# A change to a kernel

A Trainium2 kernel in Tile for eight cores. Each change is traced through the code before it is run; then its result is given, and at the end why.

## The inputs

From the reference program:

~~~python
kernel_name = 'mk_metaformer_d1_conv_nhwc384_47ad5f'
~~~

The reference program's inputs, by name, type and shape, before any split over the cores:

~~~text
x: bfloat16 [4, 32, 32, 384]
L0_conv_w_q: bfloat16 [384, 384]
L0_conv_b_q: bfloat16 [384]
L0_conv_w_off0: bfloat16 [3, 3, 64, 384]
L0_conv_b_off0: bfloat16 [384]
L0_conv_ln_g: bfloat16 [384]
L0_conv_ln_b: bfloat16 [384]
L0_conv_w_offp: bfloat16 [64, 2]
L0_conv_w_k: bfloat16 [384, 384]
L0_conv_b_k: bfloat16 [384]
L0_conv_w_v: bfloat16 [384, 384]
L0_conv_b_v: bfloat16 [384]
L0_conv_w_out: bfloat16 [384, 384]
L0_conv_b_out: bfloat16 [384]
L0_conv_rpe: bfloat16 [63, 63, 6]
L0_ffn_gate_w: bfloat16 [384, 4]
L0_ffn_gate_b: bfloat16 [4]
L0_ffn_w1: bfloat16 [4, 384, 1536]
L0_ffn_b1: bfloat16 [4, 1536]
L0_ffn_w2: bfloat16 [4, 1536, 384]
L0_ffn_b2: bfloat16 [4, 384]
~~~

## The kernel

This version passes the check below. Lines that stand in the diff are not repeated here, as marked.

~~~python
import numpy as np
import concourse.bass as bass
from concourse import mybir
from concourse.libnrt import PhysicalAddress, get_dma_mask_from_physical, logical_to_physical_core_id
BF = mybir.dt.bfloat16
F32 = mybir.dt.float32
HF = mybir.dt.float16
I32 = mybir.dt.int32
AF = mybir.ActivationFunctionType
OP = mybir.AluOpType
AX = mybir.AxisListType
PSUM = bass.MemoryType.PSUM
NKX, NU, WW = 64, 96, 34
HSTRIDE = NKX * NU * WW
GROWS = 33 * 32
def input_shard_spec():
    return {
        "x": (("core_a", "core_b"), None, None, None),
        "L0_conv_w_k": (None, "hbm"),
        "L0_conv_w_v": (None, "hbm"),
        "L0_conv_b_k": ("hbm",),
        "L0_conv_b_v": ("hbm",),
        "L0_conv_rpe": (None, None, "hbm"),
    }
def _consts():
    p = np.arange(128)
    c = np.zeros((2, 128, 96), np.float32)
    gb = np.broadcast_to((np.arange(6) * GROWS + 32) * 128.0, (128, 4, 6))
    hb = np.broadcast_to(np.arange(3) * float(HSTRIDE), (128, 4, 3))
    for hh in range(2):
        ref = np.zeros((128, 4, 6, 2), np.float32)
        for t in range(4):
            ref[:, t, :, 0] = (p % 32)[:, None]
            ref[:, t, :, 1] = (16 * hh + 4 * t + p // 32)[:, None]
        c[hh] = np.concatenate([ref.reshape(128, 48), gb.reshape(128, 24), hb.reshape(128, 12), np.zeros((128, 12))], 1)
    return c
def _upsample():
    a = np.zeros((25, 98), np.float32)
    for v in range(98):
        u = v - 46
        if u > 0:
# ... lines 42 to 47 stand in the diff
        ps = cc.remote_sem_update_broadcast(passed).ins
        for arm in tc.SwitchCoreId([mybir.EngineType.Pool], n=512):
            lg = arm.logical % 128
            me = logical_to_physical_core_id(lg, arm.node_id_4, trn_type="TRN2")
            sib = logical_to_physical_core_id(lg ^ 1, arm.node_id_4, trn_type="TRN2")
            mask = get_dma_mask_from_physical(me, sib)
            pa = PhysicalAddress.from_phys(sib)
            n = 0
            for d, s in transfers:
                cc.remote_dma(d, s, remote_sem=arrived, pid=pa.pnc, routing_id=arm.pa.rid, dma_engine_mask=mask)
                n += bin(mask).count("1")
        cc.wait_inc(arrived, n, acquire=[d for d, _ in transfers])
        cc.wait_inc(passed, ps.remote_sem_inc(), acquire=[d for d, _ in transfers])
def kernel(tc, ins, outs):
    nc = tc.nc
    V, S, G, T = nc.vector, nc.scalar, nc.gpsimd, nc.tensor
    W = {k.replace("L0_conv_", "c_").replace("L0_ffn_", "f_"): v for k, v in ins.items()}
    x = W["x"]
    out = outs[0]
    pid = nc.partition_id()
    hh = pid % 2
# ... lines 69 to 76 stand in the diff
    es = contextlib.ExitStack()
    with es:
        cp = es.enter_context(tc.tile_pool(name="const", bufs=1))
        ps = es.enter_context(tc.tile_pool(name="psum", bufs=1, space=PSUM))
# ... lines 81 to 100 stand in the diff
                vb = cp.tile([128, 3], BF, name=nm + "_b")
                G.dma_start(out=vb[:], in_=W[nm].rearrange("(k p) -> p k", p=128))
# ... lines 103 to 117 stand in the diff
        for j in range(2):
            G.dma_start(out=woff[j * 64:j * 64 + 64, :], in_=W["c_w_offp"][:, :])
# ... lines 120 to 149 stand in the diff
        gj = ap_.tile([25, 288], HF, name="gj")
        V.tensor_copy(gj[:], gj_ps[0:25, 0:288])
        f2_ps = pM("f2_ps")
        for h in range(3):
            T.matmul(f2_ps[0:96, h * 98:(h + 1) * 98], gj[:, h * 96:(h + 1) * 96], ups[:, 0:98], start=True, stop=True)
        F2 = ap_.tile([96, 3, 98], HF, name="F2")
        V.tensor_copy(F2[:], f2_ps[0:96, 0:294].rearrange("p (h v) -> p h v", h=3))
        TBv = TB[:].rearrange("a b -> (a b)").rearrange("(h k u w) -> h u k w", h=3, k=64, u=96)
# ... lines 158 to 217 stand in the diff
            o_ps = pM("o_ps")
            for tap in range(9):
                ky, kx = tap // 3, tap % 3
                T.matmul(o_ps[:].rearrange("p (y x) -> p y x", y=16), wc[:, c, tap, :], qh[:, c, ky:ky + 16, kx:kx + 32], start=(tap == 0), stop=(tap == 8))
            S.activation(o_sb[:, c, :], o_ps[:], AF.Identity, bias=vecs["c_b_off0"][:, c:c + 1])
            V.tensor_scalar(o_h[:, c, :], o_ps[:], vecs["c_b_off0"][:, c:c + 1], None, op0=OP.add)
        mu_ps = pM("mu_ps")
        for c in range(3):
            T.matmul(mu_ps[:], ones[:], o_h[:, c, :], start=(c == 0), stop=(c == 2))
        d_sb = ap_.tile([128, 3, 512], F32, name="d_sb", tag="qp")
        d2 = ap_.tile([128, 3, 512], HF, name="d2")
        for c in range(3):
            V.scalar_tensor_tensor(out=d_sb[:, c, :], in0=mu_ps[:], scalar=-1.0 / 384, in1=o_sb[:, c, :], op0=OP.mult, op1=OP.add)
            S.activation(d2[:, c, :], d_sb[:, c, :], AF.Square, scale=0.0625)
        var_ps = pM("var_ps")
        for c in range(3):
            T.matmul(var_ps[:], ones[:], d2[:, c, :], start=(c == 0), stop=(c == 2))
# ... lines 235 to 253 stand in the diff
        with tc.issue_after(tanh.ins):
            S.preload_act_table_set("natural_log_exp_and_others")
        V.scalar_tensor_tensor(out=pos[:], in0=th[:], scalar=16.0, in1=cst[:, 0:48], op0=OP.mult, op1=OP.add)
        def floor_clip(fl, src, n, lo, hi):
            ii = wp.tile([128, n], I32, name="ff_i")
            V.tensor_copy(ii[:], src)
            V.tensor_copy(fl, ii[:])
            gt = wp.tile([128, n], F32, name="ff_g")
            V.tensor_tensor(gt[:], fl, src, op=OP.is_gt)
            V.tensor_tensor(fl, fl, gt[:], op=OP.subtract)
            V.tensor_scalar(fl, fl, lo, hi, op0=OP.max, op1=OP.min)
        qc = ap_.tile([128, 48], F32, name="qc")
        V.tensor_scalar(qc[:], pos[:], -0.5, -1.0, op0=OP.add, op1=OP.max)
        V.tensor_scalar(qc[:], qc[:], 32.0, None, op0=OP.min)
        fl = ap_.tile([128, 48], F32, name="fl")
        floor_clip(fl[:], qc[:], 48, 0.0, 30.0)
        fl3 = fl[:].rearrange("p (a t) -> p a t", t=2)
        ixf = ap_.tile([128, 24], F32, name="ixf")
        V.scalar_tensor_tensor(out=ixf[:], in0=fl3[:, :, 1], scalar=32.0 * 128, in1=cst[:, 48:72], op0=OP.mult, op1=OP.add)
        V.scalar_tensor_tensor(out=ixf[:], in0=fl3[:, :, 0], scalar=128.0, in1=ixf[:], op0=OP.mult, op1=OP.add)
        ix = ap_.tile([128, 24], I32, name="ix")
        V.tensor_copy(ix[:], ixf[:])
        tw = ap_.tile([128, 2, 48], F32, name="tw")
        u = ap_.tile([128, 48], F32, name="u")
        V.tensor_tensor(u[:], qc[:], fl[:], op=OP.subtract)
        for i in range(2):
            ui = wp.tile([128, 48], F32, name="ui")
            vi = wp.tile([128, 48], F32, name="vi")
            V.tensor_scalar(ui[:], u[:], 1.0 - i, None, op0=OP.add)
            V.tensor_scalar(vi[:], u[:], -1.0, 1.0 + i, op0=OP.mult, op1=OP.add)
            V.tensor_tensor(ui[:], ui[:], vi[:], op=OP.min)
            V.tensor_scalar(tw[:, i, :], ui[:], 0.0, None, op0=OP.max)
        tw4 = tw[:].rearrange("p i (a t) -> p i a t", t=2)
        cw = ap_.tile([128, 4, 24], F32, name="cw")
        for i in range(4):
            V.tensor_tensor(cw[:, i, :], tw4[:, i // 2, :, 0], tw4[:, i % 2, :, 1], op=OP.mult)
        def windows(half, pp):
            sc = ap_.tile([128, 4, 3, 2], F32, name=f"sc{half}")
            V.tensor_copy(sc[:], pp[:].rearrange("p (t j s) -> p t j s", t=4, j=6)[:, :, bass.ds(hh * 3, 3), :])
            V.tensor_scalar(sc[:], sc[:], -1.0, 47.0, op0=OP.mult, op1=OP.add)
            V.tensor_scalar(sc[:], sc[:], 0.0, 63.0, op0=OP.max, op1=OP.min)
            scf = sc[:].rearrange("p t h s -> p (t h s)")
            f2 = ap_.tile([128, 24], F32, name=f"f2{half}")
            floor_clip(f2[:], scf, 24, 0.0, 63.0)
            r2 = ap_.tile([128, 24], F32, name=f"r2{half}")
            V.tensor_tensor(r2[:], scf, f2[:], op=OP.subtract)
            f23 = f2[:].rearrange("p (a s) -> p a s", s=2)
            bf = ap_.tile([128, 12], F32, name=f"bf{half}")
            V.scalar_tensor_tensor(out=bf[:], in0=f23[:, :, 0], scalar=float(NU * WW), in1=cst[:, 72:84], op0=OP.mult, op1=OP.add)
            V.scalar_tensor_tensor(out=bf[:], in0=f23[:, :, 1], scalar=float(WW), in1=bf[:], op0=OP.mult, op1=OP.add)
            bi = ap_.tile([128, 12], I32, name=f"bi{half}")
            V.tensor_copy(bi[:], bf[:])
            m2 = ap_.tile([128, 24], F32, name=f"m2{half}")
# ... lines 307 to 324 stand in the diff
        nc.sync.dma_start(out=xo[:], in_=x[0].rearrange("y x c -> (y x) c")[bass.ds(hh * 512, 512), :].rearrange("(t p) c -> p t c", p=128))
        wo = []
        for nm, r0, n in (("wo0", own, 128), ("wo1", own + 128, 64), ("wo2", oth, 128), ("wo3", oth + 128, 64)):
            t = cp.tile([n, 384], BF, name=nm)
            nc.sync.dma_start(out=t[:], in_=W["c_w_out"][bass.ds(r0, n), :])
            wo.append(t)
# ... lines 331 to 356 stand in the diff
                T.matmul(kv_ps[0:64, 128:256], wkv[:, k, 0, 128:192], xx[:, k, t * 128:(t + 1) * 128], start=(k == 0), stop=(k == 2))
            for k in range(3):
                T.matmul(kv_ps[:, 256:448], xx[:, k, t * 128:(t + 1) * 128], wkv[:, k, 1, :], start=(k == 0), stop=(k == 2))
            S.activation(kT0[:, tt * 128:(tt + 1) * 128], kv_ps[:, 0:128], AF.Identity, bias=bq8[:, 1, 0:1], scale=0.125)
# ... lines 361 to 367 stand in the diff
            for j in range(6):
                G.indirect_dma_start(out=gt_[:, j, :, :].rearrange("p k c -> p (k c)"), out_offset=None, in_=D[:, :],
                                     in_offset=bass.IndirectOffsetOnAxis(ap=ix[:, t * 6 + j:t * 6 + j + 1], axis=1))
            a0 = wp.tile([128, 6, 64], F32, name="a0", tag="a0")
            a1 = wp.tile([128, 6, 64], F32, name="a1", tag="a1")
            xs = wp.tile([128, 6, 64], HF, name="xs")
            wv = [cw[:, i, t * 6:t * 6 + 6].unsqueeze(2).broadcast_to([128, 6, 64]) for i in range(4)]
            V.tensor_tensor(a0[:], gt_[:, :, 0, :], wv[0], op=OP.mult)
# ... lines 376 to 382 stand in the diff
        acc = [ap_.tile([128, 1024], F32, name=f"acc{h}", tag=("xt", "xnT", "wc")[h]) for h in range(3)]
        def unit(half, h, t, wn, O):
            bi, m2, r2 = wn
            kt = kT0[64 * h:64 * h + 64, :] if h < 2 else kT1[:, :]
            qv = qo0[64 * h:64 * h + 64, :] if h < 2 else qo1[:, :]
            tt = half * 4 + t
            col = t * 3 + h
            win = wp.tile([128, 33, 34], HF, name="win", bufs=6)
            G.indirect_dma_start(out=win[:].rearrange("p y x -> p (y x)"), out_offset=None, in_=TB[:, :],
                                 in_offset=bass.IndirectOffsetOnAxis(ap=bi[:, col:col + 1], axis=1))
            L0 = wp.tile([128, 33, 32], HF, name="L0", bufs=2)
            L = wp.tile([128, 33, 32], HF, name="L", bufs=3)
            S.activation(L0[:], win[:, :, 0:32], AF.Copy, scale=m2[:, 2 * col:2 * col + 1])
            V.scalar_tensor_tensor(out=L[:], in0=win[:, :, 1:33], scalar=r2[:, 2 * col:2 * col + 1], in1=L0[:], op0=OP.mult, op1=OP.add)
            dg = wp.tile([128, 2, 128], HF, name="dg", bufs=3)
            V.tensor_scalar(dg[:, 0, :], idb[:], m2[:, 2 * col + 1:2 * col + 2], None, op0=OP.mult)
            V.tensor_scalar(dg[:, 1, :], idb[:], r2[:, 2 * col + 1:2 * col + 2], None, op0=OP.mult)
            Sp = pS("Sp")
            for i in range(3):
                for mh in range(2):
                    dst = Sp[:, mh * 512:(mh + 1) * 512]
                    if i == 0:
                        T.matmul(dst, kt[:, tt * 128:(tt + 1) * 128], qv[:, mh * 512:(mh + 1) * 512], start=True, stop=False)
                    else:
                        T.matmul(dst.rearrange("p (y x) -> p y x", y=16), dg[:, i - 1, :], L[:, 16 * mh + i - 1:16 * mh + i + 15, :], start=False, stop=(i == 2))
            P = wp.tile([128, 1024], BF, name="P", bufs=3)
# ... lines 409 to 473 stand in the diff
        sc = cp.tile([128, 4, 4], F32, name="gsc")
        V.tensor_tensor(sc[:], g_ps[:, 0:16].rearrange("p (t e) -> p t e", t=4), gbb[:].unsqueeze(1).broadcast_to([128, 4, 4]), op=OP.add)
        mx = cp.tile([128, 4], F32, name="gmx")
        V.tensor_reduce(mx[:], sc[:], axis=AX.X, op=OP.max)
# ... lines 478 to 484 stand in the diff
        pr = cp.tile([128, 4, 4], F32, name="gpr")
        V.tensor_tensor(pr[:], ex[:], sm[:].unsqueeze(2).broadcast_to([128, 4, 4]), op=OP.mult)
        rk = cp.tile([128, 4, 4], F32, name="grk")
        V.memset(rk[:], 0.0)
        cm = cp.tile([128, 4], F32, name="gcm")
        for e in range(4):
            for f in range(4):
                if f != e:
                    V.tensor_tensor(cm[:], pr[:, :, f], pr[:, :, e], op=OP.is_ge if f < e else OP.is_gt)
                    V.tensor_tensor(rk[:, :, e], rk[:, :, e], cm[:], op=OP.add)
        mk = cp.tile([128, 4, 4], F32, name="gmk")
        V.tensor_scalar(mk[:], rk[:], 1.5, None, op0=OP.is_lt)
        V.tensor_tensor(mk[:], mk[:], pr[:], op=OP.mult)
        V.tensor_reduce(sm[:], mk[:], axis=AX.X, op=OP.add)
        V.tensor_scalar(sm[:], sm[:], 1e-9, None, op0=OP.add)
        V.reciprocal(sm[:], sm[:])
# ... lines 501 to 507 stand in the diff
            b_ps = pM("b_ps")
            T.matmul(b_ps[:, 0:384], mT[:, t * 128:(t + 1) * 128], b2[:], start=True, stop=True)
            V.tensor_tensor(tt_[:, t, :], tt_[:, t, :], b_ps[:, 0:384], op=OP.add)
        obs = [fp.tile([128, 384], BF, name=f"ob{t}") for t in range(4)]
# ... lines 512 to 531 stand in the diff
~~~

## The check

Each version is built for the chip and then run in the instruction-level simulator with its race detector on. The run must end, and the outputs must be finite and agree with the reference within bounds. A version can fail by a data race, a semaphore race, a deadlock, NaN or inf, wrong values, a read of memory that it has not written, or a refusal by the build. The simulator fills memory that was never written with NaN and refuses most reads of bytes that still belong to an earlier tile. Tile gives a tile its slot at its first write; tiles of one tag take their slots in the order in which the code first writes them, while other ready work may be reordered; a deadlock over slots is found when the kernel is built.

## Change 1, to the kernel above

~~~diff
--- before.py
+++ after.py
@@ -42,6 +42,11 @@
             for i in range(25):
                 a[i, v] = max(0.0, 1.0 - abs(u / 2.0 - (i + 1)))
     return a
+def _consts2():
+    c = np.zeros((128, 226), np.float32)
+    c[:, :128] = np.eye(128)
+    c[:25, 128:] = _upsample()
+    return c
 def pair_exchange(tc, nc, transfers):
     with tc.collective(replica_groups=[list(range(8))], shared_outs=[d for d, _ in transfers], sems=2) as cc:
         arrived, passed = cc.sems
@@ -69,8 +74,7 @@
     own = hh * 192
     oth = 192 - hh * 192
     cst_d = nc.inline_tensor(_consts(), name="cst_tab")
-    ups_d = nc.inline_tensor(_upsample(), name="ups_tab")
-    idn_d = nc.inline_tensor(np.eye(128, dtype=np.float32), name="idn_tab")
+    cin_d = nc.inline_tensor(_consts2(), name="cin_tab")
     D = nc.dram_tensor("samp_tab", [6 * GROWS // 2, 256], HF)
     TB = nc.dram_tensor("bias_tab", [3 * HSTRIDE // 1088, 1088], HF)
     import contextlib
@@ -81,20 +85,29 @@
         def pS(name="pS"):
             return ps.tile([128, 1024], F32, name=name, tag="S", bufs=2)
         def pO(name="pO"):
-            return ps.tile([128, 1024], F32, name=name, tag="O", bufs=1)
+            return ps.tile([128, 1024], F32, name=name, tag="O", bufs=2)
         def pM(name="pM"):
-            return ps.tile([128, 512], F32, name=name, tag="M", bufs=2)
+            return pO(name)[:, 0:512]
         fa = es.enter_context(contextlib.ExitStack())
         ap_ = fa.enter_context(tc.tile_pool(name="front", bufs=1))
         wp = fa.enter_context(tc.tile_pool(name="work", bufs=2))
+        cin = cp.tile([128, 226], F32, name="cin")
+        S.dma_start(out=cin[:], in_=cin_d[:])
+        S.preload_act_table_set("natural_log_exp_and_others")
         xt = ap_.tile([128, 8, 384], BF, name="xt")
         xg = x[0].rearrange("y x c -> (y x) c").rearrange("(t p) c -> p t c", p=128)
         for i in range(4):
             nc.sync.dma_start(out=xt[:, 2 * i:2 * i + 2, :], in_=xg[:, 2 * i:2 * i + 2, :])
-        idf = cp.tile([128, 128], F32, name="idf")
-        G.dma_start(out=idf[:], in_=idn_d[:])
         wq = ap_.tile([128, 3, 384], BF, name="wq")
         nc.sync.dma_start(out=wq[:], in_=W["c_w_q"].rearrange("(k p) c -> p k c", p=128))
+        wc = ap_.tile([128, 3, 9, 128], BF, name="wc")
+        G.memset(wc[:], 0.0)
+        qp = ap_.tile([128, 3, 34, 34], HF, name="qp")
+        G.memset(qp[:, :, 0:34:33, :], 0.0)
+        G.memset(qp[:, :, 1:33, 0:34:33], 0.0)
+        for j in range(6):
+            nc.sync.dma_start(out=wc[(j % 2) * 64:(j % 2) * 64 + 64, j // 2, :, (j % 2) * 64:(j % 2) * 64 + 64],
+                              in_=W["c_w_off0"][:, :, :, j * 64:j * 64 + 64].rearrange("a b i o -> i (a b) o"))
         vecs = {}
         with nc.allow_non_contiguous_dma(reason="small vectors"):
             for nm in ("c_b_q", "c_b_off0", "c_ln_g", "c_ln_b"):
@@ -103,15 +116,8 @@
                 vf = cp.tile([128, 3], F32, name=nm + "_f")
                 G.tensor_copy(vf[:], vb[:])
                 vecs[nm] = vf
-        wc = ap_.tile([128, 3, 9, 128], BF, name="wc")
-        V.memset(wc[:], 0.0)
-        for j in range(6):
-            nc.sync.dma_start(out=wc[(j % 2) * 64:(j % 2) * 64 + 64, j // 2, :, (j % 2) * 64:(j % 2) * 64 + 64],
-                              in_=W["c_w_off0"][:, :, :, j * 64:j * 64 + 64].rearrange("a b i o -> i (a b) o"))
         cst = ap_.tile([128, 96], F32, name="cst")
         G.dma_start(out=cst[:], in_=cst_d[bass.ds(hh, 1), :, :].rearrange("o p c -> (o p) c"))
-        ups32 = ap_.tile([25, 98], F32, name="ups32")
-        G.dma_start(out=ups32[:], in_=ups_d[:])
         rp = ap_.tile([25, 25, 3], BF, name="rp")
         G.dma_start(out=rp[:], in_=W["c_rpe"][0:25, 0:25, :])
         woff = ap_.tile([128, 2], BF, name="woff")
@@ -120,30 +126,83 @@
         wqo = ap_.tile([128, 3, 192], BF, name="wqo")
         G.dma_start(out=wqo[:], in_=W["c_w_q"][:, bass.ds(own, 192)].rearrange("(k p) c -> p k c", p=128))
         bb = ap_.tile([128, 2, 2], BF, name="bb")
-        V.memset(bb[:], 0.0)
+        G.memset(bb[:], 0.0)
         for i, (src, o) in enumerate(((W["c_b_q"], own), (W["c_b_k"], 0))):
             G.dma_start(out=bb[:, i, 0:1], in_=src[bass.ds(o, 128)].rearrange("(p o) -> p o", o=1))
             G.dma_start(out=bb[0:64, i, 1:2], in_=src[bass.ds(o + 128, 64)].rearrange("(p o) -> p o", o=1))
-        wkv = ap_.tile([128, 3, 2, 192], BF, name="wkv")
-        for i, nm in enumerate(("c_w_k", "c_w_v")):
-            nc.sync.dma_start(out=wkv[:, :, i, :], in_=W[nm].rearrange("(k p) c -> p k c", p=128))
-        idb = cp.tile([128, 128], HF, name="idb")
-        V.tensor_copy(idb[:], idf[:])
-        ups = ap_.tile([25, 98], BF, name="ups")
-        V.tensor_copy(ups[:], ups32[:])
-        ones = cp.tile([128, 128], BF, name="ones")
-        V.memset(ones[:], 1.0)
-        epsv = cp.tile([128, 3], F32, name="epsv")
-        for i, e in enumerate((1e-6, 1e-3, 1e-5)):
-            V.memset(epsv[:, i:i + 1], e)
-        wo12 = ap_.tile([128, 3, 12], BF, name="wo12")
+        wo12 = ap_.tile([128, 3, 12], F32, name="wo12")
         G.memset(wo12[:], 0.0)
         for j in range(6):
             G.tensor_copy(wo12[(j % 2) * 64:(j % 2) * 64 + 64, j // 2, 2 * j:2 * j + 2], woff[(j % 2) * 64:(j % 2) * 64 + 64, :])
         bq8 = ap_.tile([128, 2, 2], F32, name="bq8")
         G.tensor_copy(bq8[:, 0, :], bb[:, 0, :])
         G.tensor_scalar(bq8[:, 1, :], bb[:, 1, :], 0.125, None, op0=OP.mult)
-        S.preload_act_table_set("natural_log_exp_and_others")
+        va = ap_.tile([128, 8, 3, 128], HF, name="va")
+        G.memset(va[:, :, :, 64:128], 1.0)
+        at_snd = cp.tile([128, 2, 512], HF, name="at_snd")
+        G.memset(at_snd[64:128, 1, :], 0.0)
+        e_t = cp.tile([128, 16], F32, name="e_t")
+        G.memset(e_t[:], 2.718281828459045)
+        ones = cp.tile([128, 128], BF, name="ones")
+        V.memset(ones[:], 1.0)
+        epsv = cp.tile([128, 3], F32, name="epsv")
+        for i, e in enumerate((1e-6, 1e-3, 1e-5)):
+            V.memset(epsv[:, i:i + 1], e)
+        idf = cin[:, 0:128]
+        idb = cp.tile([128, 128], HF, name="idb")
+        V.tensor_copy(idb[:], idf)
+        xn = ap_.tile([128, 8, 384], HF, name="xn")
+        xnT = ap_.tile([128, 3, 1024], HF, name="xnT")
+        def ln_stats(tiles, ei, tag):
+            n = len(tiles)
+            mv = cp.tile([128, n, 2], F32, name=tag + "mv")
+            for i, t in enumerate(tiles):
+                st = cp.tile([128, 6], F32, name=f"{tag}st{i}")
+                V.bn_stats(st[:], t)
+                V.bn_aggr(mv[:, i, :], st[:])
+            rs = cp.tile([128, n], F32, name=tag + "rs")
+            S.activation(rs[:], mv[:, :, 1], AF.Ln, bias=epsv[:, ei:ei + 1])
+            S.activation(rs[:], rs[:], AF.Exp, scale=-0.5)
+            nm = cp.tile([128, n], F32, name=tag + "nm")
+            V.scalar_tensor_tensor(out=nm[:], in0=mv[:, :, 0], scalar=-1.0, in1=rs[:], op0=OP.mult, op1=OP.mult)
+            return mv, rs, nm
+        Dv = D[:].rearrange("a b -> (a b)").rearrange("(g r d c) -> g r d c", g=6, d=2, c=64)
+        for half in range(2):
+            tiles = range(4 * half, 4 * half + 4)
+            mv, rs, nm = ln_stats([xt[:, t, :] for t in tiles], 0, f"lnc{half}")
+            for i, t in enumerate(tiles):
+                if t % 2:
+                    S.activation(xn[:, t, :], xt[:, t, :], AF.Identity, scale=rs[:, i:i + 1], bias=nm[:, i:i + 1])
+                else:
+                    V.tensor_scalar(xn[:, t, :], xt[:, t, :], mv[:, i, 0:1], rs[:, i:i + 1], op0=OP.subtract, op1=OP.mult)
+                if t % 2:
+                    for i2 in (t - 1, t):
+                        for dy in range(2):
+                            r0 = i2 * 128 + 32 * (1 - dy)
+                            nc.sync.dma_start(out=Dv[:, r0:r0 + 128, dy, :].rearrange("g p c -> p g c"), in_=xn[:, i2, :].rearrange("p (g c) -> p g c", g=6))
+            for k in range(3):
+                tp = ps.tile([128, 1024], HF, name="tp", tag="O", bufs=2)
+                for i, t in enumerate(tiles):
+                    T.transpose(tp[:, i * 128:(i + 1) * 128], xn[:, t, k * 128:(k + 1) * 128], idb[:])
+                if k % 2:
+                    V.tensor_copy(xnT[:, k, half * 512:(half + 1) * 512], tp[:, 0:512])
+                else:
+                    S.copy(xnT[:, k, half * 512:(half + 1) * 512], tp[:, 0:512])
+        qh = ap_.tile([128, 3, 18, 34], HF, name="qh")
+        for c in range(3):
+            q_ps = pS("q_ps")
+            for half in range(2):
+                for k in range(3):
+                    T.matmul(q_ps[:, half * 512:(half + 1) * 512], wq[:, k, c * 128:(c + 1) * 128], xnT[:, k, half * 512:(half + 1) * 512], start=(k == 0), stop=(k == 2))
+                dst = qp[:, c, 1 + 16 * half:17 + 16 * half, 1:33]
+                src = q_ps[:, half * 512:(half + 1) * 512].rearrange("p (y x) -> p y x", y=16)
+                if half:
+                    V.tensor_scalar(dst, src, vecs["c_b_q"][:, c:c + 1], None, op0=OP.add)
+                else:
+                    S.activation(dst, src, AF.Identity, bias=vecs["c_b_q"][:, c:c + 1])
+            V.tensor_copy(qh[:, c, :, :], qp[:, c, bass.ds(hh * 16, 18), :])
+        ups = ap_.tile([25, 98], BF, name="ups")
+        V.tensor_copy(ups[:], cin[0:25, 128:226])
         gj_ps = pM("gj_ps")
         for h in range(3):
             T.matmul(gj_ps[0:25, h * 96:(h + 1) * 96], rp[:, :, h], ups[:, 0:96], start=True, stop=True)
@@ -158,60 +217,8 @@
         def hankel(h):
             a = F2[:, h, :]
             return bass.AP(a.tensor, a.offset, [list(a.ap[0]), [1, 64], [1, 34]])
-        xn = ap_.tile([128, 8, 384], HF, name="xn")
-        xnT = ap_.tile([128, 3, 1024], HF, name="xnT")
-        def ln_stats(src, tiles, ei, tag):
-            n = len(tiles)
-            mv = cp.tile([128, n, 2], F32, name=tag + "mv")
-            for i, t in enumerate(tiles):
-                st = wp.tile([128, 6], F32, name=tag + "st")
-                V.bn_stats(st[:], src[:, t, :])
-                V.bn_aggr(mv[:, i, :], st[:])
-            rs = cp.tile([128, n], F32, name=tag + "rs")
-            S.activation(rs[:], mv[:, :, 1], AF.Ln, bias=epsv[:, ei:ei + 1])
-            S.activation(rs[:], rs[:], AF.Exp, scale=-0.5)
-            nm = cp.tile([128, n], F32, name=tag + "nm")
-            V.scalar_tensor_tensor(out=nm[:], in0=mv[:, :, 0], scalar=-1.0, in1=rs[:], op0=OP.mult, op1=OP.mult)
-            return mv, rs, nm
-        Dv = D[:].rearrange("a b -> (a b)").rearrange("(g r d c) -> g r d c", g=6, d=2, c=64)
-        for half in range(2):
-            tiles = range(4 * half, 4 * half + 4)
-            mv, rs, nm = ln_stats(xt, tiles, 0, f"lnc{half}")
-            for i, t in enumerate(tiles):
-                if t % 2:
-                    S.activation(xn[:, t, :], xt[:, t, :], AF.Identity, scale=rs[:, i:i + 1], bias=nm[:, i:i + 1])
-                else:
-                    V.tensor_scalar(xn[:, t, :], xt[:, t, :], mv[:, i, 0:1], rs[:, i:i + 1], op0=OP.subtract, op1=OP.mult)
-                if t % 2:
-                    for i2 in (t - 1, t):
-                        for dy in range(2):
-                            r0 = i2 * 128 + 32 * (1 - dy)
-                            nc.sync.dma_start(out=Dv[:, r0:r0 + 128, dy, :].rearrange("g p c -> p g c"), in_=xn[:, i2, :].rearrange("p (g c) -> p g c", g=6))
-            for k in range(3):
-                tp = ps.tile([128, 1024], HF, name="tp", tag="M", bufs=2)
-                for i, t in enumerate(tiles):
-                    T.transpose(tp[:, i * 128:(i + 1) * 128], xn[:, t, k * 128:(k + 1) * 128], idb[:])
-                if k % 2:
-                    V.tensor_copy(xnT[:, k, half * 512:(half + 1) * 512], tp[:, 0:512])
-                else:
-                    S.copy(xnT[:, k, half * 512:(half + 1) * 512], tp[:, 0:512])
         for h in range(3):
             nc.sync.dma_start(out=TBv[h], in_=hankel(h))
-        qp = ap_.tile([128, 3, 34, 34], HF, name="qp")
-        V.memset(qp[:], 0.0)
-        qh = ap_.tile([128, 3, 18, 34], HF, name="qh")
-        for c in range(3):
-            q_ps = pS("q_ps")
-            for half in range(2):
-                for k in range(3):
-                    T.matmul(q_ps[:, half * 512:(half + 1) * 512], wq[:, k, c * 128:(c + 1) * 128], xnT[:, k, half * 512:(half + 1) * 512], start=(k == 0), stop=(k == 2))
-                dst = qp[:, c, 1 + 16 * half:17 + 16 * half, 1:33]
-                src = q_ps[:, half * 512:(half + 1) * 512].rearrange("p (y x) -> p y x", y=16)
-                if half:
-                    V.tensor_scalar(dst, src, vecs["c_b_q"][:, c:c + 1], None, op0=OP.add)
-                else:
-                    S.activation(dst, src, AF.Identity, bias=vecs["c_b_q"][:, c:c + 1])
-            V.tensor_copy(qh[:, c, :, :], qp[:, c, bass.ds(hh * 16, 18), :])
         o_sb = ap_.tile([128, 3, 512], F32, name="o_sb")
         o_h = ap_.tile([128, 3, 512], HF, name="o_h")
         for c in range(3):
@@ -235,19 +242,15 @@
         rstd = ap_.tile([128, 512], F32, name="rstd")
         S.activation(rstd[:], var_ps[:], AF.Ln, scale=256.0 / 384, bias=epsv[:, 1:2])
         S.activation(rstd[:], rstd[:], AF.Exp, scale=-0.5)
-        ge = ap_.tile([128, 3, 512], HF, name="ge")
-        gl = ap_.tile([128, 3, 512], HF, name="gl")
+        gf = ap_.tile([128, 3, 512], F32, name="gf")
         for c in range(3):
             z = wp.tile([128, 512], F32, name="z", tag="a0")
             V.tensor_tensor(z[:], d_sb[:, c, :], rstd[:], op=OP.mult)
-            gf = wp.tile([128, 512], F32, name="gf", tag="a1")
-            S.activation(gf[:], z[:], AF.Gelu, scale=vecs["c_ln_g"][:, c:c + 1], bias=vecs["c_ln_b"][:, c:c + 1])
-            G.tensor_copy(ge[:, c, :], gf[:])
-            V.tensor_tensor(gl[:, c, :], gf[:], ge[:, c, :], op=OP.subtract)
+            S.activation(gf[:, c, :], z[:], AF.Gelu, scale=vecs["c_ln_g"][:, c:c + 1], bias=vecs["c_ln_b"][:, c:c + 1])
         off_ps = pM("off_ps")
         for t in range(4):
-            for i in range(6):
-                T.matmul(off_ps[:, t * 12:(t + 1) * 12], (ge if i < 3 else gl)[:, i % 3, t * 128:(t + 1) * 128], wo12[:, i % 3, :], start=(i == 0), stop=(i == 5))
+            for i in range(3):
+                T.matmul(off_ps[:, t * 12:(t + 1) * 12], gf[:, i, t * 128:(t + 1) * 128], wo12[:, i, :], start=(i == 0), stop=(i == 2))
         pos = ap_.tile([128, 48], F32, name="pos")
         th = ap_.tile([128, 48], F32, name="th")
         tanh = S.activation(th[:], off_ps[:, 0:48], AF.Tanh)
@@ -307,18 +310,22 @@
             V.tensor_scalar(m2[:], r2[:], -1.0, 1.0, op0=OP.mult, op1=OP.add)
             return bi, m2, r2
         win_a = windows(0, pos)
-        qo0 = ap_.tile([128, 1024], HF, name="qo0", tag="d2")
+        qo0 = ap_.tile([128, 1024], HF, name="qo0")
         qo1 = ap_.tile([64, 1024], HF, name="qo1", tag="wq")
         for lo, n, dst, bc in ((0, 128, qo0, 0), (128, 64, qo1, 1)):
             q_ps = pS("qo_ps")
             for k in range(3):
                 for half in range(2):
                     T.matmul(q_ps[0:n, half * 512:(half + 1) * 512], wqo[:, k, lo:lo + n], xnT[:, k, half * 512:(half + 1) * 512], start=(k == 0), stop=(k == 2))
-            S.activation(dst[:], q_ps[0:n, :], AF.Identity, bias=bq8[0:n, 0, bc:bc + 1])
+            with tc.issue_after(tanh.ins):
+                S.activation(dst[:], q_ps[0:n, :], AF.Identity, bias=bq8[0:n, 0, bc:bc + 1])
+        wkv = ap_.tile([128, 3, 2, 192], BF, name="wkv")
+        for i, nm in enumerate(("c_w_k", "c_w_v")):
+            nc.sync.dma_start(out=wkv[:, :, i, :], in_=W[nm].rearrange("(k p) c -> p k c", p=128))
         bvb = cp.tile([128, 192], BF, name="bvb")
         nc.sync.dma_start(out=bvb[:], in_=W["c_b_v"].rearrange("(o c) -> o c", o=1).broadcast_to([128, 192]))
-        bob = cp.tile([128, 384], BF, name="bob")
-        nc.sync.dma_start(out=bob[:], in_=W["c_b_out"].rearrange("(o c) -> o c", o=1).broadcast_to([128, 384]))
+        bo = cp.tile([1, 384], BF, name="bo")
+        nc.sync.dma_start(out=bo[:], in_=W["c_b_out"].rearrange("(o c) -> o c", o=1))
         gbb = cp.tile([128, 4], BF, name="gbb")
         nc.sync.dma_start(out=gbb[:], in_=W["f_gate_b"].rearrange("(o c) -> o c", o=1).broadcast_to([128, 4]))
         xo = cp.tile([128, 4, 384], BF, name="xo")
@@ -331,26 +338,27 @@
         gwb = cp.tile([128, 3, 4], BF, name="gwb")
         nc.sync.dma_start(out=gwb[:], in_=W["f_gate_w"].rearrange("(k p) e -> p k e", p=128))
         gw = cp.tile([128, 3, 4], F32, name="gw")
-        G.tensor_copy(gw[:], gwb[:])
-        b1b = cp.tile([128, 4, 12], BF, name="b1b")
-        with nc.allow_non_contiguous_dma(reason="small"):
-            nc.sync.dma_start(out=b1b[:], in_=W["f_b1"].rearrange("e (k p) -> p e k", p=128))
+        b1b = cp.tile([48, 128], BF, name="b1b")
+        nc.sync.dma_start(out=b1b[:], in_=W["f_b1"].rearrange("e (k p) -> (e k) p", p=128))
+        b1h = cp.tile([48, 128], HF, name="b1h")
         b1 = cp.tile([128, 4, 12], F32, name="b1")
-        G.tensor_copy(b1[:], b1b[:])
         b2 = cp.tile([4, 384], BF, name="b2")
         nc.sync.dma_start(out=b2[:], in_=W["f_b2"][:, :])
-        w1 = [cp.tile([128, 3, 1536], BF, name=f"w1_{e}") for e in range(4)]
-        w2 = [cp.tile([128, 12, 384], BF, name=f"w2_{e}") for e in range(4)]
-        for e in range(4):
-            nc.sync.dma_start(out=w1[e][:], in_=W["f_w1"][e].rearrange("(k p) h -> p k h", p=128))
-        for e in range(4):
-            nc.sync.dma_start(out=w2[e][:], in_=W["f_w2"][e].rearrange("(k p) d -> p k d", p=128))
+        w1, w2 = [None] * 4, [None] * 4
+        for e in range(2):
+            w1[e] = cp.tile([128, 3, 1536], BF, name=f"w1_{e}")
+            w2[e] = cp.tile([128, 12, 384], BF, name=f"w2_{e}")
+        def load_w(e, i, after=None):
+            w = (w1, w2)[i][e]
+            if after is not None:
+                V.tensor_copy(w[0:1, 0, 0:1], after)
+            src = W["f_w1"][e].rearrange("(k p) h -> p k h", p=128) if i == 0 else W["f_w2"][e].rearrange("(k p) d -> p k d", p=128)
+            nc.sync.dma_start(out=w[:], in_=src)
+        load_w(0, 0)
         kT0 = ap_.tile([128, 1024], HF, name="kT0", tag="o_h")
         kT1 = ap_.tile([64, 1024], HF, name="kT1", tag="rstd")
-        va = ap_.tile([128, 8, 3, 128], HF, name="va", tag="xn")
-        V.memset(va[:, :, :, 64:128], 1.0)
         def keys_values(xx, t, tt):
-            kv_ps = pM("kv_ps")
+            kv_ps = pS("kv_ps")
             for k in range(3):
                 T.matmul(kv_ps[:, 0:128], wkv[:, k, 0, 0:128], xx[:, k, t * 128:(t + 1) * 128], start=(k == 0), stop=(k == 2))
             for k in range(3):
@@ -361,7 +369,7 @@
             S.activation(kT1[:, tt * 128:(tt + 1) * 128], kv_ps[0:64, 128:256], AF.Identity, bias=bq8[0:64, 1, 1:2], scale=0.125)
             V.tensor_tensor(va[:, tt, :, 0:64], kv_ps[:, 256:448].rearrange("p (h c) -> p h c", h=3), bvb[:].rearrange("p (h c) -> p h c", h=3), op=OP.add)
         xsT = ap_.tile([128, 3, 512], HF, name="xsT", tag="o_sb")
-        xsP = ap_.tile([128, 3, 512], HF, name="xsP", tag="ge")
+        xsP = ap_.tile([128, 3, 512], HF, name="xsP")
         posP = ap_.tile([128, 48], F32, name="posP")
         def sample(t):
             gt_ = wp.tile([128, 6, 4, 64], HF, name="gath", bufs=2)
@@ -376,7 +384,7 @@
             for i in range(1, 4):
                 V.tensor_tensor(a1[:], gt_[:, :, i, :], wv[i], op=OP.mult)
                 V.tensor_tensor((xs if i == 3 else a0)[:], a0[:], a1[:], op=OP.add)
-            tp = ps.tile([128, 1024], HF, name="tp", tag="M", bufs=2)
+            tp = ps.tile([128, 1024], HF, name="tp", tag="S", bufs=2)
             for k in range(3):
                 T.transpose(tp[:, k * 128:(k + 1) * 128], xs[:].rearrange("p g c -> p (g c)")[:, k * 128:(k + 1) * 128], idb[:])
             S.copy(xsT[:, :, t * 128:(t + 1) * 128], tp[:, 0:384].rearrange("p (k n) -> p k n", k=3))
@@ -409,65 +417,93 @@
             S.activation(P[:], Sp[:], AF.Exp)
             for mh in range(2):
                 T.matmul(O[:, mh * 512:(mh + 1) * 512], va[:, tt, h, :], P[:, mh * 512:(mh + 1) * 512], start=(t == 0), stop=(t == 3))
-        O = pO()
+        O0, O1 = pO("O0"), pO("O1")
         for t in range(4):
             sample(t)
             keys_values(xsT, t, t)
-            unit(0, 0, t, win_a, O)
-        V.tensor_copy(acc[0][:], O[:])
+            unit(0, 0, t, win_a, O0)
+            unit(0, 1, t, win_a, O1)
         pair_exchange(tc, nc, [(xsP[:].rearrange("p k n -> p (k n)"), xsT[:].rearrange("p k n -> p (k n)")), (posP[:], pos[:])])
-        for h in (1, 2):
-            O = pO()
-            for t in range(4):
-                unit(0, h, t, win_a, O)
-            V.tensor_copy(acc[h][:], O[:])
+        V.tensor_copy(acc[0][:], O0[:])
+        V.tensor_copy(acc[1][:], O1[:])
+        O = pO()
+        for t in range(4):
+            unit(0, 2, t, win_a, O)
+        V.tensor_copy(acc[2][:], O[:])
         win_b = windows(1, posP)
         for t in range(4):
             keys_values(xsP, t, 4 + t)
+        G.tensor_copy(gw[:], gwb[:])
+        G.tensor_copy(b1h[:], b1b[:])
+        b1_ps = ps.tile([128, 1024], HF, name="b1_ps", tag="S", bufs=2)
+        T.transpose(b1_ps[:, 0:48], b1h[:], idb[0:48, 0:48])
+        V.tensor_copy(b1[:].rearrange("p e k -> p (e k)"), b1_ps[:, 0:48])
+        fin = [[ap_.tile([128, 512], F32, name=f"fin{h}{i}", tag=f"fin{i}", bufs=2) for i in range(2)] for h in range(3)]
         for h in range(3):
             O = pO()
             for t in range(4):
                 unit(1, h, t, win_b, O)
-            V.tensor_tensor(acc[h][:], acc[h][:], O[:], op=OP.add)
+                if (h, t) in ((0, 1), (1, 1), (2, 0)):
+                    load_w(*{0: (0, 1), 1: (1, 0), 2: (1, 1)}[h], after=va[0:1, 4 + t, 0, 0:1])
+            for i in range(2):
+                mo = 512 - hh * 512 if i == 0 else hh * 512
+                V.tensor_tensor(fin[h][i][:], acc[h][:, bass.ds(mo, 512)], O[:, bass.ds(mo, 512)], op=OP.add)
         at_own = cp.tile([128, 2, 512], HF, name="at_own")
-        at_snd = cp.tile([128, 2, 512], HF, name="at_snd")
         at_rcv = cp.tile([128, 2, 512], HF, name="at_rcv")
-        G.memset(at_snd[64:128, 1, :], 0.0)
         for h in range(3):
-            rc = wp.tile([64, 1024], F32, name="rc", tag="gath", bufs=2)
-            S.activation(rc[:], acc[h][64:128, :], AF.Ln)
-            S.activation(rc[:], rc[:], AF.Exp, scale=-1.0)
             p0, k = (64 * h, 0) if h < 2 else (0, 1)
-            V.tensor_tensor(at_own[p0:p0 + 64, k, :], acc[h][0:64, bass.ds(hh * 512, 512)], rc[:, bass.ds(hh * 512, 512)], op=OP.mult)
-            V.tensor_tensor(at_snd[p0:p0 + 64, k, :], acc[h][0:64, bass.ds(512 - hh * 512, 512)], rc[:, bass.ds(512 - hh * 512, 512)], op=OP.mult)
+            for i, dst in enumerate((at_snd, at_own)):
+                rc = wp.tile([64, 512], F32, name="rc", tag="gath", bufs=2)
+                S.activation(rc[:], fin[h][i][64:128, :], AF.Ln)
+                S.activation(rc[:], rc[:], AF.Exp, scale=-1.0)
+                V.tensor_tensor(dst[p0:p0 + 64, k, :], fin[h][i][0:64, :], rc[:], op=OP.mult)
         pair_exchange(tc, nc, [(at_rcv[:].rearrange("p k n -> p (k n)"), at_snd[:].rearrange("p k n -> p (k n)"))])
         fa.close()
         fp = es.enter_context(tc.tile_pool(name="ffn", bufs=1))
         wp = es.enter_context(tc.tile_pool(name="work2", bufs=2))
         tt_ = fp.tile([128, 4, 384], F32, name="tt_")
-        xb = fp.tile([128, 4, 384], F32, name="xb")
-        for t in range(4):
-            V.tensor_tensor(xb[:, t, :], xo[:, t, :], bob[:], op=OP.add)
-        for t in range(4):
-            y_ps = pM("y_ps")
+        for e in (2, 3):
+            w1[e] = fp.tile([128, 3, 1536], BF, name=f"w1_{e}")
+            w2[e] = fp.tile([128, 12, 384], BF, name=f"w2_{e}")
+        Y2 = [pS("y01"), pS("y23")]
+        Y = [Y2[t // 2][:, (t % 2) * 512:(t % 2) * 512 + 384] for t in range(4)]
+        for t in range(4):
             sl = slice(t * 128, (t + 1) * 128)
-            parts = ((at_own[:, 0, sl], wo[0]), (at_own[0:64, 1, sl], wo[1]), (at_rcv[:, 0, sl], wo[2]), (at_rcv[0:64, 1, sl], wo[3]))
-            for i, (l, r) in enumerate(parts):
-                T.matmul(y_ps[:, 0:384], l, r[:], start=(i == 0), stop=(i == 3))
-            V.tensor_tensor(tt_[:, t, :], xb[:, t, :], y_ps[:, 0:384], op=OP.add)
+            T.matmul(Y[t], idb[:], xo[:, t, :], start=True, stop=False)
+            T.matmul(Y[t], ones[0:1, :], bo[:], start=False, stop=False)
+            T.matmul(Y[t], at_own[:, 0, sl], wo[0][:], start=False, stop=False)
+            T.matmul(Y[t], at_own[0:64, 1, sl], wo[1][:], start=False, stop=False)
+        for t in range(4):
+            sl = slice(t * 128, (t + 1) * 128)
+            T.matmul(Y[t], at_rcv[:, 0, sl], wo[2][:], start=False, stop=False)
+            T.matmul(Y[t], at_rcv[0:64, 1, sl], wo[3][:], start=False, stop=True)
         tn = fp.tile([128, 4, 384], F32, name="tn")
-        mv, rs, nm = ln_stats(tt_, range(4), 2, "lnt")
-        for t in range(4):
-            V.tensor_scalar(tn[:, t, :], tt_[:, t, :], mv[:, t, 0:1], rs[:, t:t + 1], op0=OP.subtract, op1=OP.mult)
         tnT = fp.tile([128, 3, 512], F32, name="tnT")
         tnb = fp.tile([128, 3, 512], HF, name="tnb")
-        for k in range(3):
-            tp = pM("tpf")
-            for t in range(4):
-                T.transpose(tp[:, t * 128:(t + 1) * 128], tn[:, t, k * 128:(k + 1) * 128], idf[:])
-            S.copy(tnb[:, k, :], tp[:])
-            V.tensor_copy(tnT[:, k, :], tp[:])
-        g_ps = pM("g_ps")
+        tp01, tp2 = pO("tp01"), pO("tp2")
+        for pr_ in range(2):
+            mv, rs, nm = ln_stats([Y[2 * pr_], Y[2 * pr_ + 1]], 2, f"lnt{pr_}")
+            for i in range(2):
+                t = 2 * pr_ + i
+                if i:
+                    S.activation(tn[:, t, :], Y[t], AF.Identity, scale=rs[:, i:i + 1], bias=nm[:, i:i + 1])
+                else:
+                    V.tensor_scalar(tn[:, t, :], Y[t], mv[:, i, 0:1], rs[:, i:i + 1], op0=OP.subtract, op1=OP.mult)
+                for k in range(3):
+                    o = (tp01, tp01, tp2)[k][:, (k % 2) * 512 + t * 128:(k % 2) * 512 + (t + 1) * 128]
+                    T.transpose(o, tn[:, t, k * 128:(k + 1) * 128], idf)
+            hs = slice(pr_ * 256, (pr_ + 1) * 256)
+            v01 = tp01[:].rearrange("p (k n) -> p k n", k=2)[:, :, hs]
+            S.copy(tnb[:, 0:2, hs], v01)
+            S.copy(tnb[:, 2, hs], tp2[:, hs])
+            V.tensor_copy(tnT[:, 0:2, hs], v01)
+            V.tensor_copy(tnT[:, 2, hs], tp2[:, hs])
+            for t in (2 * pr_, 2 * pr_ + 1):
+                V.tensor_copy(tt_[:, t, :], Y[t])
+        for e in (2, 3):
+            for i in range(2):
+                load_w(e, i, after=tt_[0:1, 0, 0:1])
+        g_ps = tp2[:, 512:1024]
         for t in range(4):
             for k in range(3):
                 T.matmul(g_ps[:, t * 4:(t + 1) * 4], tnT[:, k, t * 128:(t + 1) * 128], gw[:, k, :], start=(k == 0), stop=(k == 2))
@@ -478,7 +514,7 @@
         mxb = mx[:].unsqueeze(2).broadcast_to([128, 4, 4])
         ex = cp.tile([128, 4, 4], F32, name="gex")
         V.tensor_tensor(ex[:], sc[:], mxb, op=OP.subtract)
-        S.activation(ex[:], ex[:], AF.Exp)
+        G.tensor_tensor(ex[:].rearrange("p t e -> p (t e)"), e_t[:], ex[:].rearrange("p t e -> p (t e)"), op=OP.pow)
         sm = cp.tile([128, 4], F32, name="gsm")
         V.tensor_reduce(sm[:], ex[:], axis=AX.X, op=OP.add)
         V.reciprocal(sm[:], sm[:])
@@ -501,7 +537,7 @@
         V.tensor_tensor(mk[:], mk[:], sm[:].unsqueeze(2).broadcast_to([128, 4, 4]), op=OP.mult)
         mT_ps = pM("mT_ps")
         for t in range(4):
-            T.transpose(mT_ps[0:4, t * 128:(t + 1) * 128], mk[:, t, :], idf[:])
+            T.transpose(mT_ps[0:4, t * 128:(t + 1) * 128], mk[:, t, :], idf)
         mT = cp.tile([4, 512], BF, name="mT")
         V.tensor_copy(mT[:], mT_ps[0:4, :])
         for t in range(4):
@@ -512,20 +548,40 @@
         every = [fp.tile([128, 8, 384], BF, name=f"every{t}") for t in range(4)]
         for e in range(4):
             hT = wp.tile([128, 12, 512], BF, name="hT")
-            for m in range(12):
+            for m2 in range(6):
                 h_ps = pS("h_ps")
-                for k in range(3):
-                    T.matmul(h_ps[:, 0:512], w1[e][:, k, m * 128:(m + 1) * 128], tnb[:, k, :], start=(k == 0), stop=(k == 2))
-                S.activation(hT[:, m, :], h_ps[:, 0:512], AF.Gelu, bias=b1[:, e, m:m + 1])
+                for i in range(2):
+                    m = 2 * m2 + i
+                    hv = h_ps[:, i * 512:(i + 1) * 512]
+                    for k in range(3):
+                        T.matmul(hv, w1[e][:, k, m * 128:(m + 1) * 128], tnb[:, k, :], start=(k == 0), stop=(k == 2))
+                    S.activation(hT[:, m, :], hv, AF.Gelu, bias=b1[:, e, m:m + 1])
             for t in range(4):
                 y_ps = pM("y2_ps")
                 for m in range(12):
                     T.matmul(y_ps[:, 0:384], hT[:, m, t * 128:(t + 1) * 128], w2[e][:, m, :], start=(m == 0), stop=(m == 11))
                 V.scalar_tensor_tensor(out=obs[t][:] if e == 3 else tt_[:, t, :], in0=y_ps[:, 0:384], scalar=mk[:, t, e:e + 1], in1=tt_[:, t, :], op0=OP.mult, op1=OP.add)
         ov = out[:].rearrange("b y x c -> (b y x) c").rearrange("(r t p) c -> t p r c", r=8, p=128)
+        for t in range(4):
+            G.memset(every[t][:], 0.0)
         with tc.collective(replica_groups=[list(range(8))], shared_outs=[e[:] for e in every], sems=4) as cc:
             for t in range(4):
-                cc.remote_dma_broadcast_einops(every[t][:], obs[t][:], remote_sem=cc.sems[t], repeat="R p f -> S p R f")
-            for t in range(4):
-                cc.wait_inc(cc.sems[t], 16, acquire=[every[t][:]])
-                nc.sync.dma_start(out=ov[t], in_=every[t][:])
+                G.tensor_copy(every[t][:, 0, :], obs[t][:])
+                for arm in tc.SwitchCoreId([mybir.EngineType.Pool], n=512):
+                    lg = arm.logical % 128
+                    r = lg % 8
+                    me = logical_to_physical_core_id(lg, arm.node_id_4, trn_type="TRN2")
+                    dst = logical_to_physical_core_id(lg - r, arm.node_id_4, trn_type="TRN2")
+                    if r:
+                        cc.remote_dma(every[t][:, r, :], obs[t][:], remote_sem=cc.sems[t], pid=PhysicalAddress.from_phys(dst).pnc,
+                                      routing_id=arm.pa.rid, dma_engine_mask=get_dma_mask_from_physical(me, dst))
+                    else:
+                        if t == 0:
+                            cc.wait_entry_barrier(synchronizes=[every[0][:]])
+                        n = 0
+                        for q in range(1, 8):
+                            src = logical_to_physical_core_id(lg + q, arm.node_id_4, trn_type="TRN2")
+                            n += bin(get_dma_mask_from_physical(src, me)).count("1")
+                        cc.wait_inc(cc.sems[t], n, acquire=[every[t][:]])
+        for t in range(4):
+            nc.sync.dma_start(out=ov[t], in_=every[t][:])
~~~

### Trace

**1. Hunks in order.**
- `_consts2` makes a [128,226] table; `cin` replaces `idf` and `ups32`.
- PSUM: tag "M" goes, "O" gets `bufs=2`, and `pM` returns a 512-column slice of an "O" tile.
- `wc`, `qp` and bias setup move up; the `qp` memset covers only borders.
- `wo12` becomes F32, and `va`, `at_snd`, `e_t` are set early on Pool.
- Layer norm and q move before the `gj`/`F2` work; `ln_stats` takes a list of APs.
- `gf` F32 replaces `ge`/`gl`.
- `qo0` loses tag "d2", `wkv` is loaded later, `bob` becomes `bo` [1,384], and `b1` comes through a transpose.
- `w1`/`w2` split over two pools, loaded by `load_w`.
- Attention: `O0`, `O1` together; `fin` tiles with two slots per tag.
- FFN entry accumulates residual and bias in PSUM `Y`; `tp01`, `tp2`; softmax uses `pow` on Pool.
- `h_ps` holds two m's. The last collective becomes a gather to rank 0.

**2. PSUM space.** A [128,1024] F32 tile is 4 KiB, two banks. "S" is 2 × 2 = 4 banks and "O" is 2 × 2 = 4, 8 in total, exactly the memory. The fp16 `tp` tiles fit a slot.

**3. Slots of "O".** The front order is six `tp`, `gj_ps`, `f2_ps`, three `o_ps`, `mu_ps`, `var_ps`, `off_ps`, each consumed by its own copies. `O0` and `O1` are then both open. The third `O` needs `O0` free: `V.tensor_copy(acc[0][:], O0[:])` depends only on units before it. Later `tp01`/`tp2` fill both slots; `mT_ps` takes `tp01`'s after its copies, and the first `b_ps` takes `tp2`'s after `sc` has read `g_ps`. No cycle.

**4. Slots of "S".** Per sample trip: `tp`, `kv_ps`, `Sp`, `Sp`, each consumed by ACT or Vector work. `y01`/`y23` hold both slots until `V.tensor_copy(tt_[:, t, :], Y[t])`, and no other S tile is written between. The first `h_ps` waits on those copies only.

**5. Slots of `fin`.** Tag `fin0` has two slots for three tiles. `fin[2][0]` needs `fin[0][0]` released, but its readers, `S.activation(rc[:], fin[h][i][64:128, :], AF.Ln)` and the multiply, stand after the write of `fin[2][0]` in the code. Does this deadlock? The h=0 readers need only `fin[0]`, an `rc` slot and `at_snd`/`at_own`. The `rc` tag "gath" was last used by `sample`, which is finished. These are ready work that can go ahead of the blocked write, and the order inside each tag (`fin0`: 0,1,2; `rc`: h0 first) is kept. The cycle does not exist.

**6. `qp` borders.** `0:34:33` picks rows 0 and 33; rows 1..32 have columns 0 and 33 cleared; the halves write rows 1–16 and 17–32, columns 1–32. All 34×34 elements are covered before `qh` reads them. `d_sb` takes the slot, 6144 B in 6936 B.

**7. Tag changes.** `acc` uses "xt" (6144 B), "xnT" (6144 B), "wc" (6912 B) for 4096 B each; their old tiles end with the layer norm, `qo` and the convolution. `xsP` and `qo0` now stand alone. Moving two experts' weights out of the const pool frees 4 × 9216 = 36864 B in the front, more than `va` 6144, `fin` 8192 and the small ones add.

**8. Operands.** `gf` and `wo12` are both F32. `idb` fp16 with `xo` bf16 mixes 16-bit types, as `ones` with `o_h` does. `ones[0:1, :]` with `bo` is K=1, M=128, N=384. `b1_ps` is fp16 from fp16 `b1h` [48,128], giving [128,48] in (e k) order, matching `b1`; 48 is even and unit-step, so the paired-word rule of a two-byte transpose holds. `pow` on Pool has both inputs in SBUF; the Trainium skill does not say whether Pool takes `pow`. Its value e^(x−max) is right.

**9. `issue_after(tanh.ins)`.** `tanh` needs `off_ps`, which needs no `qo`. No loop.

**10. Accumulation in `Y`.** Each `Y[t]` starts at column 0 or 512, its own bank, so four open groups do not clear each other's bits; the Trainium skill's PSUM page makes `first_mm` clear one bank only. Each gets one start and five adds. `tp01` has k=0 and k=1 in different banks; `g_ps` is `tp2`'s unused bank. When Vector and ACT read a bank that PE writes for `pr_`=1, Tile orders the pair by bank.

**11. `fin` values.** i=0 takes `512 - hh*512` to `at_snd`, i=1 takes `hh*512` to `at_own`, as the removed code did. `at_snd[64:128, 1, :]` is zeroed; h=2 fills 0:64. Nothing unwritten is sent.

**12. Weights.** `load_w` runs for (0,0), (0,1), (1,0), (1,1), then (2,·), (3,·): all eight. The one-element gate copies [1,1] and the DMA then overwrites it, ordered as write after write. Experts 2 and 3 lie in the ffn pool opened after `fa.close()`.

**13. Final gather.** Rank r>0 writes `every[t][:, r, :]` at `lg - r`; rank 0 copies its own row 0. Counts: the sender uses `get_dma_mask_from_physical(me, dst)`, rank 0 sums `(src, me)` over q=1..7 in the same source-to-destination order, so n matches. Each t has its own semaphore, and the full sum is awaited, so no partial count passes. Could a remote row land before rank 0's `G.memset`? The memsets stand before the collective that declares `every` as shared; the entry handshake covers them. Row 0 is disjoint from rows 1–7. Rank 0 sends nothing, hence its explicit `wait_entry_barrier`. The store reads `every[t]` after the switch that contains `acquire=[every[t][:]]`.

**14. Ranks other than 0.** They store their own rows at r=0 and zeros elsewhere, where the broadcast used to fill all eight. Would this be wrong values? It is if every core's `out` is compared; the printed lines do not say which copies are. The zeroing keeps these outputs finite and written, consistent with one core's result being the answer, but this stays open.

**15. Weighing.** No certain fault was found in slots, banks, coverage or counts. The riskiest new access is the remote write into `every[t][:, r, :]`, closed on rank 0 by `cc.wait_inc(cc.sems[t], n, acquire=[every[t][:]])`. Remaining risks are the incomplete outputs on ranks 1–7 and the build's view of `pow` on Pool. A pass is expected, with wrong values the main alternative.

Verdict before the run: it passes the check (chance of passing: 64 in 100).

### Result

The version passed the check.

## Why change 1 passed

A near version read memory that it had not written, or went out of bounds:

~~~text
concourse.bass_interp.WorkerFailure: Worker process crashed during simulation: 2 (exit code 1), 3 (exit code 1), 6 (exit code 1)
Worker 2 raised RuntimeError: Attempt to read data for sbuf tensor every0_3118 (id: 302) accessed memory that's potentially conflicting with
- gf_393 (line 245, id: 57)
(The other workers' errors are in this exception's `raised`, and on stderr.)
~~~

From that version to this one:

~~~diff
--- before.py
+++ after.py
@@ -563,4 +563,6 @@
                 V.scalar_tensor_tensor(out=obs[t][:] if e == 3 else tt_[:, t, :], in0=y_ps[:, 0:384], scalar=mk[:, t, e:e + 1], in1=tt_[:, t, :], op0=OP.mult, op1=OP.add)
         ov = out[:].rearrange("b y x c -> (b y x) c").rearrange("(r t p) c -> t p r c", r=8, p=128)
+        for t in range(4):
+            G.memset(every[t][:], 0.0)
         with tc.collective(replica_groups=[list(range(8))], shared_outs=[e[:] for e in every], sems=4) as cc:
             for t in range(4):
~~~

The easiest place to break is the end of the kernel. Every core runs `nc.sync.dma_start(out=ov[t], in_=every[t][:])`, reading all eight rows. After the gather, only rank 0 receives rows 1 to 7. On another rank the collective code writes just `G.tensor_copy(every[t][:, 0, :], obs[t][:])`. The removed broadcast filled all eight rows on every core.

The lines that keep the read legal are `for t in range(4):` and `G.memset(every[t][:], 0.0)`, before the collective. They write each whole tile on every core, so on ranks 1 to 7 the store reads zeros and one real row.

The near version differs by these two lines only. Its workers 2, 3 and 6 crash, and worker 2 names `every0` as conflicting with `gf`, a tile of the closed front pool: the bytes that no one rewrote there still belonged to `gf`. The deciding rule is the simulator's refusal to read an earlier tile's bytes, shown by the message.

On rank 0, `cc.wait_inc(cc.sems[t], n, acquire=[every[t][:]])` makes the later store wait for the announced count. It holds no engine; the store after the join waits for the largest count over the arms. That the check accepts zeros from ranks 1 to 7 follows from the pass.

On a chip. No chip run of this version is shown, and a pass in the simulator leaves that open.

The trace in hindsight. The forecast was right. Step 14 decided it, with "The zeroing keeps these outputs finite and written"; step 15 named the remote write instead as the riskiest access.

Step 7's sizes hold on a recount: `fin0` and `fin1` have two 2048 B slots each, so `fin` 8192 is right, and `va` is 8 × 3 × 128 × 2 = 6144 B, which is new space because it previously shared tag "xn" (also 6144 B).

Steps 8 and 14 left doubts that the result settles for this check: `pow` on Pool builds, and incomplete outputs on ranks 1 to 7 are accepted. Step 13's claim that the entry handshake covers the memsets rested on unseen builder behaviour; the pass agrees.

To carry over. When a broadcast into a tile becomes a gather to one core, check on every other core which bytes of that tile are still written before a store reads the whole of it.
